# A change to a kernel

A Trainium2 kernel in raw Bass. Each change is traced through the code before it is run; then its result is given, and at the end why.

## The inputs

From the reference program:

~~~python
kernel_name = 'mk_seq_postln_d1_jaxref_r4_1978d0'
~~~

The reference program's inputs, by name, type and shape:

~~~text
L0_attn_x: float32 [4, 1024, 256]
L0_attn_Wq: float32 [256, 256]
L0_attn_Wk: float32 [256, 256]
L0_attn_Wv: float32 [256, 256]
L0_attn_Wfc: float32 [256, 256]
L0_ffn_router_weight: float32 [32, 256]
L0_ffn_router_bias: float32 [32]
L0_ffn_gate_w: float32 [32, 128, 256]
L0_ffn_up_w: float32 [32, 128, 256]
L0_ffn_down_w: float32 [32, 256, 128]
L0_ffn_shared_gate_w: float32 [256, 256]
L0_ffn_shared_up_w: float32 [256, 256]
L0_ffn_shared_down_w: float32 [256, 256]
~~~

## The kernel

This version passes the check below. Parts that the changes do not touch are left out, as marked.

~~~python
from contextlib import ExitStack
import concourse.bass as bass
from concourse import mybir
F32 = mybir.dt.float32
BF16 = mybir.dt.bfloat16
U32 = mybir.dt.uint32
I32 = mybir.dt.int32
ALU = mybir.AluOpType
ACT = mybir.ActivationFunctionType
AX = mybir.AxisListType.X
P = 128
NTOK, DM = 4096, 256
NT = NTOK // P
KC = DM // P
NH = 16
HD = DM // NH
NE, EI = 32, 128
TOPK, NGROUP = 4, 4
GSZ = NE // NGROUP
SHI = 256
SCALE = 2.5
EPS = 1e-5
CT = 512
CH = NTOK // CT
TPC = CT // P
SLOT = 8
GRP = CT // SLOT
QB, KB = 2, 4
HALF = 2
# ... lines 30 to 38 stand in the diff
assert NE == 1 << EBITS
SLOTS = 2 * P
PADS = SLOTS + SLOTS // QUAD
REGION = NTOK + P
XROWS = NE * REGION + QUAD * P
NOWHERE = 1 << 18
# ... lines 45 to 50 stand in the diff
    q_slots = nc.dram_tensor("q_slots", [CH, SLOT, DM, GRP], F32).ap()
    k_slots = nc.dram_tensor("k_slots", [CH, SLOT, DM, GRP], F32).ap()
    v_slots = nc.dram_tensor("v_slots", [CH, SLOT, DM, GRP], F32).ap()
    o_slots = nc.dram_tensor("o_slots", [CH, SLOT, DM, GRP], F32).ap()
    with ExitStack() as ctx:
# ... lines 56 to 61 left out
        def over(tensor, at, *shape):
            size = 1
            for n in shape:
                size *= n
            part = tensor[:, at:at + size]
            if len(shape) == 2:
                return part.rearrange("p (a b) -> p a b", a=shape[0])
            if len(shape) == 3:
                return part.rearrange("p (a b c) -> p a b c", a=shape[0], b=shape[1])
            return part
        wqkv_sb = sb("wqkv_sb", [P, KC, 3 * DM])
        wfc_sb = sb("wfc_sb", [P, KC, DM])
        wr_sb = sb("wr_sb", [P, KC, NE])
        bias_sb = sb("bias_sb", [P, NE])
        wsgu_sb = sb("wsgu_sb", [P, KC, 2 * SHI])
        wsd_sb = sb("wsd_sb", [P, SHI // P, DM])
        wgu_sb = sb("wgu_sb", [P, NE * KC * 2 * EI])
        wd_sb = sb("wd_sb", [P, NE * DM])
        prod = sb("prod", [P, 25 * DM])
        ident = sb("ident", [P, P])
# ... lines 82 to 91 left out
        t2_mask = sb("t2_mask", [P, 2])
# ... lines 93 to 95 left out
        PTx = over(wgu_sb, 10240, HALF, 4 * SUP, 2 * NH)
        soft = over(wgu_sb, 12288, HALF, 512)
        expd = over(wgu_sb, 13312, HALF, 512)
        PT = over(wgu_sb, 14336, HALF, 512)
        O_sb = over(wgu_sb, 15360, HD * GRP)
        xT_sb = [over(wd_sb, i * 1024, KC, CT) for i in range(2)]
        QT = over(wd_sb, 2048, KC, CT)
        KT = over(wd_sb, 3072, KC, CT)
        VT = over(wd_sb, 4096, KC, CT)
        OT = [over(wd_sb, 5120 + i * 1024, KC, CT) for i in range(2)]
# ... lines 106 to 113 stand in the diff
        psum_row = sb("psum_row", [P, HALF, 4 * SUP])
        prec = sb("prec", [P, HALF, 4 * SUP])
        stats = sb("stats", [P, TPC, 6])
        mvt = sb("mvt", [P, TPC, 2])
# ... lines 118 to 123 stand in the diff
        sig = sb("sig", [P, TPC, NE])
# ... lines 125 to 163 left out
        before = sb("before", [1, SLOTS // QUAD], U32)
# ... lines 165 to 173 left out
        ws = [over(prod, 8 * DM + 4 * ROW + 8 * P + i * 2 * KC * 2 * EI, 2, KC * 2 * EI) for i in range(2)]
        zt = [over(wgu_sb, i * TPC * TOPK * DM, TPC * TOPK, DM).rearrange("p (t k) c -> p t k c", k=TOPK)
# ... lines 176 to 182 stand in the diff
        y_ready res_ready st mvs veps_ready rstd_ready x1_ready
        x1T_ps x1T_copied logits_ready eneg_ready gu_ready th_ready gth_ready hs_ready sd_ready sx_ready
# ... lines 185 to 189 left out
        S = {name: sem(name) for name in SEMS}
# ... lines 191 to 197 left out
        NSMALL = 5 * 16
        NCONST = 13
# ... lines 200 to 214 left out
        def fill_padding(eng, first, last, filled):
            with eng.Fori(first, last) as e:
                row = eng.value_load(tab[0:1, bass.ds(e + PADS, 1)], min_val=0, max_val=XROWS - P)
# ... lines 218 to 223 stand in the diff
                if n >= 2:
                    sp.wait_ge(S["proj_ready"], 6 * (n - 1))
                sp.dma_start(xT_sb[n % 2][:, :, :], xT[n * P:(n + 1) * P, :].rearrange("p (k t) -> p k t", k=KC))\
                    .then_inc(xT_loaded[n % 2], 16)
            def load_x(n):
                if n >= 2:
                    sp.wait_ge(S["res_ready"], 2 * (n - 1))
                sp.dma_start(x_sb[n % 2][:, :, :],
                             x[n * CT:(n + 1) * CT, :].rearrange("(k p) c -> p k c", p=P))\
                    .then_inc(x_loaded[n % 2], 16)
            def write_slots(dram, tensor, n, done, landed):
                sp.wait_ge(S["evac"], 6 * n + done)
                for hh in range(KC):
                    sp.dma_start(slot_rows(dram, n)[hh * P:(hh + 1) * P],
                                 tensor[:, hh, :].rearrange("p (t g) -> p t g", t=SLOT))\
                        .then_inc(landed, 16)
            def write_v(n):
                sp.wait_ge(S["evac"], 6 * n + 6)
                for hh in range(KC):
                    for t in range(2):
                        sp.dma_start(v_slots[n].rearrange("(c t) r g -> t r c g", t=2)[t, hh * P:(hh + 1) * P],
                                     VT[:, hh, t * 256:(t + 1) * 256].rearrange("p (c g) -> p c g", c=4))\
                            .then_inc(S["v_wr"], 16)
            def read_q(n):
                sp.wait_ge(S["q_wr"], 32 * (n + 1))
                if n:
                    sp.wait_ge(S["s_ready"], 2 * n)
                rows = q_slots[n].rearrange("t (d h) g -> (t d) (h g)", d=HD)
                for half in range(QB):
                    sp.dma_start(Q2[half * 64:(half + 1) * 64, half * 1024:(half + 1) * 1024],
                                 rows[half * 64:(half + 1) * 64, :]).then_inc(S["q_rd"], 16)
            def read_k(n):
                sp.wait_ge(S["k_wr"], 32 * (n + 1))
                rows = k_slots[n].rearrange("t (d h) g -> (t d) (h g)", d=HD)
                for t in range(SLOT):
                    sp.dma_start(K2[t * HD:(t + 1) * HD, (t % KB) * 1024:(t % KB + 1) * 1024],
                                 rows[t * HD:(t + 1) * HD, :]).then_inc(S["k_rd"], 16)
            def read_v(n):
                sp.wait_ge(S["v_wr"], 64 * (n + 1))
                if n:
                    sp.wait_ge(S["o_ready"], 2 * n)
                rows = v_slots[n].rearrange("t (j d) g -> (t j) (d g)", d=HD)
                for c in range(KB):
                    sp.dma_start(V2[c * 32:(c + 1) * 32, c * 1024:(c + 1) * 1024],
                                 rows[c * 32:(c + 1) * 32, :]).then_inc(S["v_rd"], 16)
            def write_o(n):
                sp.wait_ge(S["o_copied"], 2 * (n + 1))
                sp.dma_start(o_slots[n].rearrange("t (h d) g -> (t h) (d g)", d=HD), O_sb).then_inc(S["o_wr"], 16)
            def read_o(n):
                sp.wait_ge(S["o_wr"], 16 * (n + 1))
                if n >= 2:
                    sp.wait_ge(S["y_ready"], 2 * (n - 1))
                for hh in range(KC):
                    sp.dma_start(OT[n % 2][:, hh, :].rearrange("p (t g) -> p t g", t=SLOT),
                                 slot_rows(o_slots, n)[hh * P:(hh + 1) * P]).then_inc(S["o_rd"], 16)
            load_xT(0)
            sp.dma_start(wqkv_sb[:, :, :], wqkv).then_inc(S["qkv_w"], 16)
            load_xT(1)
            for dst, src in ((wfc_sb[:, :, :], wfc), (wr_sb[:, :, :], wr), (wsgu_sb[:, :, :], wsgu),
# ... lines 283 to 318 stand in the diff
            fill_padding(sp, FILL_ACT, FILL_SP, S["filled_sp"])
            for i in range(TPC):
                sp.wait_ge(scattered[i], 16 * TOPK * CH)
            sp.wait_ge(S["filled_act"], 16 * FILL_ACT)
            sp.wait_ge(S["filled_sp"], 16 * (FILL_SP - FILL_ACT))
            sp.wait_ge(S["filled_pool"], 16 * (NE - FILL_SP))
# ... lines 325 to 349 left out
        def _(pool):
# ... lines 351 to 369 left out
            pool.affine_select(out=ident[:, :], in_=ident[:, :], compare_op=ALU.is_equal, fill=0.0,
                               base=0, pattern=[[-1, P]], channel_multiplier=1).then_inc(S["consts"], 1)
            pool.affine_select(out=before_b[:, :], in_=before_b[:, :], compare_op=ALU.is_gt, fill=0.0,
                               base=0, pattern=[[1, P]], channel_multiplier=-1).then_inc(S["consts"], 1)
            pool.iota(pad_rows[:, ID:ID + 1], [[0, 1]], base=NOWHERE, channel_multiplier=1,
                      allow_small_or_imprecise_dtypes=True).then_inc(S["consts"], 1)
            pool.memset(ranks_sb[:, TPC, :], 0.0).then_inc(S["consts"], 1)
            assert NCONST == 13
            pool.wait_ge(S["masks"], 4)
# ... lines 379 to 392 stand in the diff
                    pool.wait_ge(S["staged"], TPC * e + i + 1)
                    for k in range(TOPK):
                        pool.indirect_dma_start(
# ... lines 396 to 410 stand in the diff
                wait_apart(pool, S["ids_ready"], pair * 2 + par + 1)
                wait_apart(pool, S["cy_copied"], pair * 2 + par + 1)
# ... lines 413 to 435 left out
        def _(act):
            act.wait_ge(S["consts"], NCONST)
# ... lines 438 to 469 stand in the diff
                    act.wait_ge(S["o_ready"], 2 * p + hf + 1)
                    if p and hf == 0:
                        act.wait_ge(S["o_wr"], 16 * p)
                    to = O_sb.rearrange("p (d c f i) -> p f i c d", d=HD, c=4, f=HALF)
# ... lines 474 to 508 stand in the diff
            def copy_xT(n, par):
# ... lines 510 to 512 left out
                act.activation(xtT[par][:, :], banks[2][:, :], ACT.Copy).then_inc(S["cX_copied"], 1)
            def copy_y(n, par, old):
# ... lines 515 to 518 left out
                for j in range(2):
                    last = act.activation(y_sb[par][:, j, :], banks[6 + par][:, j * DM:(j + 1) * DM], ACT.Copy,
                                          scale=kept[par][:, j, 1:2])
# ... lines 522 to 535 left out
            for g in range(CH):
# ... lines 537 to 539 left out
                for t in range(TPC):
                    last = act.activation(o2[g % 2][:, t, :],
# ... lines 542 to 547 left out
            for i in range(2):
                act.wait_ge(stored[i], 16 * (CH // 2))
        @block.tensor
        def _(pe):
            pe.wait_ge(S["qkv_w"], 16)
            def mm(dst, lhsT, rhs, k, n):
# ... lines 554 to 562 stand in the diff
                                  OT[b % 2][:, k, i * P:(i + 1) * P], wfc_sb[:, k, :], k, KC)
                    if i % 2:
                        last.then_inc(S["y_ready"], 1)
            q_cols = Q2.rearrange("p (m g) -> p m g", g=GRP)
            k_cols = K2.rearrange("p (m g) -> p m g", g=GRP)
            v_cols = V2.rearrange("p (m g) -> p m g", g=GRP)
# ... lines 569 to 578 stand in the diff
                            g = c * 2 * SUP + hf * SUP + i
# ... lines 580 to 602 stand in the diff
                    for k in range(TOPK):
                        pe.matmul(ranks[:, i, :], before_b[:, :], onehot[:, i, k, :], start=False, stop=False)
                for i in range(TPC):
                    n = TPC - i
                    for k in range(TOPK):
                        last = pe.matmul(ranks[:, i + 1:, :], ones_b[:, :],
                                         onehot[:, i, k, :].unsqueeze(1).broadcast_to([P, n, NE]),
                                         start=False, stop=(i == TPC - 1 and k == TOPK - 1))
# ... lines 611 to 618 stand in the diff
                    for k in range(KC):
                        last = mm(banks[j % 2][:, :], wqkv_sb[:, k, j * P:(j + 1) * P], xT_sb[a % 2][:, k, :], k, KC)
# ... lines 621 to 633 stand in the diff
                                q = 2 * half + tb
                                at = 4 * i + 2 * tb + half
                                last = mm(banks[4 + hf][32 * q:32 * (q + 1), i * 64:(i + 1) * 64],
                                          PTx[:, hf, at, :],
                                          v_cols[:, :, q * 2 * SUP + hf * SUP + i], 0, 1)
# ... lines 639 to 694 stand in the diff
                if not (isinstance(n, int) and n < 1):
                    pe.wait_ge(S["cX_copied"], n)
                for j in range(2):
                    for k in range(KC):
                        c = (j * KC + k) * P
                        last = pe.transpose(banks[2][:, c:c + P], xt[par][:, j, k * P:(k + 1) * P], ident[:, :])
                last.then_inc(S["cX_ps"], 1)
            word = [None]
            def pairs(quad, par, has_prev, has_next):
# ... lines 704 to 712 left out
                for j in range(2):
                    for u in range(2):
                        for k in range(KC):
                            c = (j * KC + k) * P
                            w = (2 * k + u) * EI
                            last = mm(banks[par][:, (2 * u + j) * P:(2 * u + j + 1) * P],
# ... lines 719 to 745 left out
        def _(dve):
# ... lines 747 to 750 left out
            dve.tensor_scalar(lower[:, :], lower[:, :], 0.0, None, ALU.is_gt).then_inc(S["masks"], 1)
# ... lines 752 to 754 left out
            dve.tensor_copy(t2_mask[:, 1:2], bit_u[:, :]).then_inc(S["masks"], 1)
            dve.wait_ge(S["masks"], 3)
            dve.tensor_scalar(t2_mask[:, 0:1], t2_mask[:, 1:2], -1.0, 1.0, ALU.mult, ALU.add).then_inc(S["masks"], 1)
# ... lines 758 to 761 left out
            def residual(b):
                dve.wait_ge(x_loaded[b % 2], 16 * (b // 2 + 1))
                for pair in range(2):
                    dve.wait_ge(S["y_ready"], 2 * b + pair + 1)
                    dve.tensor_tensor(res[:, 2 * pair:2 * pair + 2, :], x_sb[b % 2][:, 2 * pair:2 * pair + 2, :],
                                      banks[pair][:, :].rearrange("p (i c) -> p i c", c=DM), ALU.add)\
                        .then_inc(S["res_ready"], 1)
                for i in range(TPC):
                    if i % 2 == 0:
                        dve.wait_ge(S["res_ready"], 2 * b + i // 2 + 1)
                    dve.bn_stats(stats[:, i, :], res[:, i, :]).then_inc(S["st"], 1)
                for i in range(TPC):
                    dve.wait_ge(S["st"], TPC * b + i + 1)
                    dve.bn_aggr(mvt[:, i, :], stats[:, i, :]).then_inc(S["mvs"], 1)
                dve.wait_ge(S["mvs"], TPC * (b + 1))
# ... lines 777 to 786 stand in the diff
            def spread(tensor, hf):
                return tensor[:, hf, :].unsqueeze(2).broadcast_to([P, 4 * SUP, NH])
            def parts(tensor, hf):
                return tensor[:, hf, :].rearrange("p (i j) -> p i j", j=NH)
            def shift(p, hf):
                dve.wait_ge(S["s_ready"], 2 * p + hf + 1)
                dve.tensor_reduce(smax[:, hf, :], score_view(hf), AX, ALU.max).then_inc(S["smax"], 1)
                dve.wait_ge(S["smax"], 2 * p + hf + 1)
                dve.tensor_tensor(parts(soft, hf), score_view(hf), spread(smax, hf), ALU.subtract)\
                    .then_inc(S["qk_shift"], 1)
            def weights(p, hf):
                dve.wait_ge(S["exp_ready"], 2 * p + hf + 1)
                dve.tensor_reduce(psum_row[:, hf, :], parts(expd, hf), AX, ALU.add).then_inc(S["p_sum"], 1)
# ... lines 800 to 804 left out
                dve.wait_ge(S["p_norm"], 2 * p + hf + 1)
# ... lines 806 to 823 stand in the diff
                                  ranks_sb[:, 0:TPC, :].unsqueeze(2).broadcast_to([P, TPC, TOPK, NE]), ALU.mult)\
                    .then_inc(S["rk"], 1)
                dve.wait_ge(S["rk"], RK * e + 2)
                dve.tensor_reduce(rank[:, :, :], wsel[:, :, :, :], AX, ALU.add).then_inc(S["rk"], 1)
                dve.wait_ge(S["rk"], RK * e + 3)
                for i in range(TPC):
                    if e:
                        dve.wait_ge(scattered[i], 16 * TOPK * e)
                dve.scalar_tensor_tensor(out=pos[:, :, :], in0=bidx[:, :, 0:TOPK], scalar=float(REGION),
                                         in1=rank[:, :, :], op0=ALU.mult, op1=ALU.add).then_inc(S["pos_ready"], 1)
            def gated(b, f):
                dve.wait_ge(S["th_ready"], 2 * b + f + 1)
                dve.scalar_tensor_tensor(out=th[:, f, :], in0=th[:, f, :], scalar=1.0, in1=banks[GB[f]][:, :],
                                         op0=ALU.add, op1=ALU.mult).then_inc(S["gth_ready"], 1)
                dve.wait_ge(S["gth_ready"], 2 * b + f + 1)
                if b and f == 0:
# ... lines 840 to 852 stand in the diff
                at(dve.reciprocal(sig[:, :, :].rearrange("p t e -> p (t e)"), eneg1[:, :]))
                after()
# ... lines 855 to 872 left out
                at(dve.tensor_tensor(beats[:, :, :, :].rearrange("p t g h -> p (t g h)"),
                                     beats[:, :, :, :].rearrange("p t g h -> p (t g h)"),
# ... lines 875 to 893 stand in the diff
                                  bidx[:, :, 0:TOPK].unsqueeze(3).broadcast_to([P, TPC, TOPK, NE]),
# ... lines 895 to 907 left out
                if b:
                    dve.wait_ge(S["staged"], TPC * b)
                dve.scalar_tensor_tensor(out=idw[:, :, :, 1], in0=w4[:, :, :], scalar=SCALE / 2,
                                         in1=wrec[:, :].unsqueeze(2).broadcast_to([P, TPC, TOPK]),
# ... lines 912 to 932 stand in the diff
                return ins.then_inc(S["b"], 1)
            def after():
                dve.wait_ge(S["b"], steps[0])
            dve.wait_ge(S["rk"], RK * (CH - 1) + 1)
# ... lines 937 to 956 left out
            after()
            at(dve.scalar_tensor_tensor(out=slot_row[:, 0:2], in0=slot_e[:, :], scalar=float(REGION),
# ... lines 959 to 964 stand in the diff
            at(dve.tensor_copy(pack[0][:, :], experts[:, :, QUAD - 1]))
            at(dve.tensor_tensor(tab[0:1, PADS:PADS + NE], region0[0:1, :], ranks_sb[0:1, TPC, :], ALU.add))
# ... lines 967 to 980 left out
            after()
# ... lines 982 to 987 stand in the diff
                if not (isinstance(n, int) and n < 2):
                    dve.wait_ge(S["kept"], n - 1)
                dve.tensor_copy(meta[par][:, :, :], xt[par][:, :, ID:ID + 2]).then_inc(S["cmeta"], 1)
            def copy_weights(n, par, quad, slot):
# ... lines 992 to 994 left out
                for j in range(2):
                    last = dve.tensor_copy(ws[par][:, j, :],
# ... lines 997 to 1059 left out
            for g in range(CH + 2):
                if chunk(g):
                    add_picks(g)
                if chunk(g - 2):
# ... lines 1064 to 1070 stand in the diff
           L0_ffn_router_bias, L0_ffn_gate_w, L0_ffn_up_w, L0_ffn_down_w, L0_ffn_shared_gate_w,
# ... lines 1072 to 1085 left out
    ins = {
# ... lines 1087 to 1107 left out
~~~

## The check

Each version is built for the chip and then run in the instruction-level simulator with its race detector on. The run must end, and the outputs must be finite and agree with the reference within bounds. A version can fail by a data race, a semaphore race, a deadlock, NaN or inf, wrong values, a read of memory that it has not written, or a refusal by the build. The simulator fills memory that was never written with NaN and refuses most reads of bytes that still belong to an earlier tile. The race detector takes semaphore waits and drains, with what follows from them, as order. Queue order serves between TensorE's matmuls and transposes, except in the row-tile case below; on another engine it does not order a compute instruction's write after an earlier compute instruction's read, whatever the distance. It also counts as data races, when nothing orders them, two engines on one PSUM bank and 32-partition quadrant, reads included; two matmuls from different row tiles of one tiling mode into one bank and quadrant; and two Pool instructions in which different Q7 cores both read or both write the same 16 partitions, the cores being counted from each operand's start partition. A wait on an engine's compute instruction covers its earlier compute instructions. Most reads of SBUF or PSUM bytes last written under another tensor's name are refused, padding included.

## Change 1, to the kernel above

~~~diff
--- before.py
+++ after.py
@@ -30,9 +30,12 @@
 SUP = GRP // 4 // HALF
 ZWAYS = 4
 GB = (2, 0)
+RING = 4
+GATES_AT = {0: 2, 1: 4, 2: 6, 3: 7}
+DOWN_AT = {0: 3, 1: 5, 2: 7, 3: 8}
 ROW = DM + 8
 ID, WT = DM, DM + 1
-FILL_ACT, FILL_SP = 10, 20
+FILL_ACT, FILL_SP = 8, 23
 QUAD = 4
 MAXTILES = NTOK * TOPK // P + NE - 1
 EBITS = 5
@@ -45,6 +48,10 @@
 assert MAXTILES + QUAD <= SLOTS
 def chunk(n):
     return 0 <= n < CH
+def gates_before(step):
+    return sum(at < step for at in GATES_AT.values())
+def downs_until(step):
+    return sum(at <= step for at in DOWN_AT.values())
 def build(nc, xT, x, wqkv, wfc, wr, rbias, wsgu, wsd, wgu, wd, out):
     xs = nc.dram_tensor("expert_rows", [XROWS, ROW], F32).ap()
     z = nc.dram_tensor("pick_rows", [TOPK * NTOK, DM], F32).ap()
@@ -106,8 +113,7 @@
         WD_EARLY, GU_EARLY = 5120 // DM, 6144 // (KC * 2 * EI)
         x_sb = [over(prod, i * 1024, TPC, DM) for i in range(2)]
         res = over(prod, 2048, TPC, DM)
-        x1 = [over(prod, 3072 + i * 1024, TPC, DM) for i in range(2)]
-        x1T_sb = over(prod, 5120, KC, CT)
+        x1T = [over(wd_sb, 7168, KC, CT)] + [over(prod, 3328 + i * 1024, KC, CT) for i in range(RING - 1)]
         th = sb("th", [P, 2, CT])
         hsT = sb("hsT", [P, 2, CT])
         smax = sb("smax", [P, HALF, 4 * SUP])
@@ -118,6 +124,7 @@
         vepst = sb("vepst", [P, TPC])
         rstdt = sb("rstdt", [P, TPC])
         sx = sb("sx", [P, NT * DM])
+        x1 = [over(sx, b * TPC * DM, TPC, DM) for b in range(CH)]
         stage = sb("stage", [P, TPC, TOPK, ROW])
         eneg = sb("eneg", [P, TPC * NE])
         eneg1 = sb("eneg1", [P, TPC * NE])
@@ -176,7 +183,7 @@
               for i in range(ZWAYS)]
         o2 = [over(wd_sb, i * TPC * DM, TPC, DM) for i in range(2)]
         banks = [bank(f"bank{i}") for i in range(8)]
-        tr_ps = banks[3]
+        tr_ps = banks[7]
         SEMS = """xT_loaded0 xT_loaded1 x_loaded0 x_loaded1 qkv_w small_w big_w consts pads cast zeros bits masks
         q_wr k_wr v_wr o_wr q_rd k_rd v_rd o_rd
         proj_ready evac s_ready smax qk_shift exp_ready p_sum p_rec p_norm pT ptx_ready o_ready o_copied
@@ -218,6 +225,8 @@
                 eng.dma_start(xs[bass.ds(row, P), :], pad_rows[:, :]).then_inc(filled, 16)
         def slot_rows(dram, n):
             return dram[n].rearrange("t r g -> r t g")
+        def turn_bank(b):
+            return 2 if b < CH - 1 else 4
         @block.sync
         def _(sp):
             def load_xT(n):
@@ -283,36 +292,48 @@
                              (wsd_sb[:, :, :], wsd), (bias_sb[:, :], rbias)):
                 sp.dma_start(dst, src).then_inc(S["small_w"], 16)
             sp.wait_ge(S["zeros"], 3)
-            for s in range(CH + 2):
-                a, p, q = s, s - 1, s - 2
-                if s == CH:
+            write_slots(q_slots, QT, 0, 2, S["q_wr"])
+            write_slots(k_slots, KT, 0, 4, S["k_wr"])
+            read_q(0)
+            read_k(0)
+            write_v(0)
+            load_xT(2)
+            write_slots(q_slots, QT, 1, 2, S["q_wr"])
+            write_slots(k_slots, KT, 1, 4, S["k_wr"])
+            write_v(1)
+            load_xT(3)
+            for s in range(CH + 1):
+                a = s + 2
+                if chunk(s):
+                    read_v(s)
+                if chunk(s - 1):
+                    write_o(s - 1)
+                    read_o(s - 1)
+                if chunk(s):
+                    load_x(s)
+                if chunk(s + 1):
+                    read_q(s + 1)
+                    read_k(s + 1)
+                if chunk(a):
+                    write_slots(q_slots, QT, a, 2, S["q_wr"])
+                    write_slots(k_slots, KT, a, 4, S["k_wr"])
+                    write_v(a)
+                    if chunk(a + 2):
+                        load_xT(a + 2)
+                if s == CH - 2:
                     sp.wait_ge(S["v_wr"], 64 * CH)
                     sp.wait_ge(S["proj_ready"], 6 * CH)
                     sp.dma_start(wd_sb[:, 0:WD_EARLY * DM], wd[:, 0:WD_EARLY * DM]).then_inc(S["big_w"], 16)
-                    sp.wait_ge(S["s_ready"], 2 * CH)
-                    width = GU_EARLY * KC * 2 * EI
-                    sp.dma_start(wgu_sb[:, 0:width], wgu[:, 0:width]).then_inc(S["big_w"], 16)
-                if chunk(q):
-                    write_o(q)
-                if chunk(p):
-                    read_v(p)
-                if chunk(q):
-                    read_o(q)
-                    load_x(q)
-                if chunk(a):
-                    write_slots(q_slots, QT, a, 2, S["q_wr"])
-                    write_slots(k_slots, KT, a, 4, S["k_wr"])
-                    read_q(a)
-                    read_k(a)
-                    write_v(a)
-                    if chunk(a + 2):
-                        load_xT(a + 2)
+            sp.wait_ge(S["s_ready"], 2 * CH)
+            width = GU_EARLY * KC * 2 * EI
+            sp.dma_start(wgu_sb[:, 0:width], wgu[:, 0:width]).then_inc(S["big_w"], 16)
             sp.wait_ge(S["o_ready"], 2 * CH)
             sp.wait_ge(S["o_rd"], 32 * CH)
             half = (GU_EARLY + 10) * KC * 2 * EI
             sp.dma_start(wgu_sb[:, width:half], wgu[:, width:half]).then_inc(S["big_w"], 16)
             sp.dma_start(wgu_sb[:, half:], wgu[:, half:]).then_inc(S["big_w"], 16)
             sp.wait_ge(S["y_ready"], 2 * CH)
+            sp.wait_ge(S["gu_ready"], 2 * (RING + 1))
             sp.dma_start(wd_sb[:, WD_EARLY * DM:NE * DM], wd[:, WD_EARLY * DM:NE * DM])\
                 .then_inc(S["big_w"], 16)
             quads = n_quads(sp)
@@ -379,14 +400,6 @@
             def invert(b):
                 pool.wait_ge(S["veps_ready"], b + 1)
                 pool.tensor_tensor(rstdt[:, :], vepst[:, :], neg_half[:, :], ALU.pow).then_inc(S["rstd_ready"], 1)
-            def expand(p, hf):
-                pool.wait_ge(S["pT"], 2 * p + hf + 1)
-                if p:
-                    pool.wait_ge(S["o_ready"], 2 * p - 1 + hf)
-                for t2 in range(QB):
-                    pool.tensor_scalar(PTx[:, hf, :, t2 * NH:(t2 + 1) * NH],
-                                       PT[:, hf, :].rearrange("p (i m) -> p i m", m=NH),
-                                       t2_mask[:, t2:t2 + 1], None, ALU.mult).then_inc(S["ptx_ready"], 1)
             def scatter_rows(e):
                 pool.wait_ge(S["pos_ready"], e + 1)
                 for i in range(TPC):
@@ -396,15 +409,11 @@
                             xs, bass.IndirectOffsetOnAxis(ap=pos[:, i, k:k + 1], axis=0),
                             stage[:, i, k, :], None, bounds_check=XROWS - 1,
                             oob_is_err=False).then_inc(scattered[i], 16)
-            for s in range(CH + 4):
-                p, b, e = s - 1, s - 3, s - 4
-                if chunk(p):
-                    for hf in range(HALF):
-                        expand(p, hf)
-                if chunk(b):
-                    invert(b)
-                if chunk(e):
-                    scatter_rows(e)
+            for s in range(CH + 2):
+                if chunk(s - 1):
+                    invert(s - 1)
+                if chunk(s - 2):
+                    scatter_rows(s - 2)
             quads = n_quads(pool)
             fill_padding(pool, FILL_SP, NE, S["filled_pool"])
             def scatter_y(pair, par):
@@ -438,32 +447,39 @@
             for i in range(QUAD):
                 act.dma_start(xs[NE * REGION + i * P:NE * REGION + (i + 1) * P, :], pad_rows[:, :])\
                     .then_inc(S["pads"], 16)
-            def exponents(p):
-                for hf in range(HALF):
-                    act.wait_ge(S["qk_shift"], 2 * p + hf + 1)
-                    act.activation(expd[:, hf, :], soft[:, hf, :], ACT.Exp, scale=HD ** -0.5)\
-                        .then_inc(S["exp_ready"], 1)
-            def stage_rows(e):
+            def exponents(p, hf):
+                act.wait_ge(S["qk_shift"], 2 * p + hf + 1)
+                act.activation(expd[:, hf, :], soft[:, hf, :], ACT.Exp, scale=HD ** -0.5)\
+                    .then_inc(S["exp_ready"], 1)
+            def expand(p, hf):
+                act.wait_ge(S["pT"], 2 * p + hf + 1)
+                if p:
+                    act.wait_ge(S["o_ready"], 2 * p - 1 + hf)
+                for t2 in range(QB):
+                    act.activation(PTx[:, hf, :, t2 * NH:(t2 + 1) * NH],
+                                   PT[:, hf, :].rearrange("p (i m) -> p i m", m=NH),
+                                   ACT.Copy, scale=t2_mask[:, t2:t2 + 1]).then_inc(S["ptx_ready"], 1)
+            def stage_rows(e, tiles):
                 act.wait_ge(S["x1_ready"], TPC * (e + 1))
                 act.wait_ge(S["idw_ready"], 2 * e + 2)
-                for i in range(TPC):
+                for i in tiles:
                     if e:
                         act.wait_ge(scattered[i], 16 * TOPK * e)
                     act.activation(stage[:, i, :, 0:DM],
-                                   x1[e % 2][:, i, :].unsqueeze(1).broadcast_to([P, TOPK, DM]), ACT.Copy)
+                                   x1[e][:, i, :].unsqueeze(1).broadcast_to([P, TOPK, DM]), ACT.Copy)
                     act.activation(stage[:, i, :, ID:ID + 2], idw[:, i, :, :], ACT.Copy).then_inc(S["staged"], 1)
-            def evacuate(a):
-                for j, (dst, landed) in enumerate(((QT, "q_wr"), (QT, "q_wr"), (KT, "k_wr"), (KT, "k_wr"))):
-                    act.wait_ge(S["proj_ready"], 6 * a + j + 1)
+            def evacuate(a, j):
+                act.wait_ge(S["proj_ready"], 6 * a + j + 1)
+                if j < 4:
+                    dst, landed = ((QT, "q_wr"), (KT, "k_wr"))[j // 2]
                     if a and j % 2 == 0:
                         act.wait_ge(S[landed], 32 * a)
                     act.activation(dst[:, j % 2, :], banks[j % 2][:, :], ACT.Copy).then_inc(S["evac"], 1)
-                for j in range(2):
-                    act.wait_ge(S["proj_ready"], 6 * a + j + 5)
-                    if a and j == 0:
+                else:
+                    if a and j == 4:
                         act.wait_ge(S["v_wr"], 64 * a)
-                    act.activation(VT[:, j, :].rearrange("p (s q g) -> p s q g", s=SLOT, q=4),
-                                   banks[j][:, :].rearrange("p (q s g) -> p s q g", s=SLOT, q=4),
+                    act.activation(VT[:, j - 4, :].rearrange("p (s q g) -> p s q g", s=SLOT, q=4),
+                                   banks[j - 4][:, :].rearrange("p (q s g) -> p s q g", s=SLOT, q=4),
                                    ACT.Copy).then_inc(S["evac"], 1)
             def copy_o(p):
                 for hf in range(HALF):
@@ -474,35 +490,61 @@
                     act.activation(to[:, hf, :, :, :],
                                    banks[4 + hf][:, :].rearrange("p (i c d) -> p i c d", c=4, d=HD), ACT.Copy)\
                         .then_inc(S["o_copied"], 1)
-            def shared_inputs(b):
+            def router_inputs(b):
                 for k in range(KC):
                     act.wait_ge(S["x1T_ps"], KC * b + k + 1)
-                    if b:
-                        act.wait_ge(S["gu_ready"], 2 * b)
-                    act.activation(x1T_sb[:, k, :], banks[2 + k][:, :], ACT.Copy).then_inc(S["x1T_copied"], 1)
+                    if b >= RING:
+                        act.wait_ge(S["gu_ready"], 2 * (b - RING + 1))
+                    act.activation(x1T[b % RING][:, k, :], banks[turn_bank(b) + k][:, :], ACT.Copy)\
+                        .then_inc(S["x1T_copied"], 1)
                 act.wait_ge(S["logits_ready"], b + 1)
                 if b:
                     act.wait_ge(S["onehot_ready"], b)
-                act.activation(eneg[:, :], banks[6][:, 0:TPC * NE], ACT.Exp, scale=-1.0).then_inc(S["eneg_ready"], 1)
-                for f in range(2):
-                    act.wait_ge(S["gu_ready"], 2 * b + f + 1)
-                    if b:
-                        act.wait_ge(S["hs_ready"], 2 * b - 1 + f)
-                    act.activation(th[:, f, :], banks[GB[f]][:, :], ACT.Tanh, scale=0.5).then_inc(S["th_ready"], 1)
-            for s in range(CH + 4):
-                a, p, q, b, e = s, s - 1, s - 2, s - 3, s - 4
-                if s == 1:
-                    evacuate(a)
-                if chunk(p):
-                    exponents(p)
-                if chunk(q):
-                    copy_o(q)
-                if chunk(e):
-                    stage_rows(e)
-                if chunk(a) and s != 1:
-                    evacuate(a)
-                if chunk(b):
-                    shared_inputs(b)
+                act.activation(eneg[:, :], banks[7][:, 0:TPC * NE], ACT.Exp, scale=-1.0)\
+                    .then_inc(S["eneg_ready"], 1)
+            def half_tanh(n, f):
+                act.wait_ge(S["gu_ready"], 2 * n + f + 1)
+                if n:
+                    act.wait_ge(S["hs_ready"], 2 * n - 1 + f)
+                act.activation(th[:, f, :], banks[GB[f]][:, :], ACT.Tanh, scale=0.5).then_inc(S["th_ready"], 1)
+            act.wait_ge(S["masks"], 4)
+            for a in range(2):
+                for j in range(6):
+                    evacuate(a, j)
+            for s in range(CH):
+                if chunk(s + 2):
+                    evacuate(s + 2, 0)
+                exponents(s, 0)
+                if chunk(s + 2):
+                    evacuate(s + 2, 1)
+                exponents(s, 1)
+                if chunk(s + 2):
+                    for j in range(2, 5):
+                        evacuate(s + 2, j)
+                expand(s, 0)
+                if chunk(s + 2):
+                    evacuate(s + 2, 5)
+                expand(s, 1)
+                if chunk(s - 2):
+                    stage_rows(s - 2, range(TPC))
+                copy_o(s)
+                if chunk(s - 1):
+                    router_inputs(s - 1)
+                for n, at in GATES_AT.items():
+                    if at == s:
+                        half_tanh(n, 0)
+                        half_tanh(n, 1)
+            stage_rows(CH - 2, range(2))
+            half_tanh(4, 0)
+            router_inputs(CH - 1)
+            half_tanh(4, 1)
+            stage_rows(CH - 2, range(2, TPC))
+            half_tanh(5, 0)
+            stage_rows(CH - 1, range(TPC))
+            half_tanh(5, 1)
+            for n in range(6, CH):
+                half_tanh(n, 0)
+                half_tanh(n, 1)
             act.wait_ge(S["tab_ready"], 1)
             fill_padding(act, 0, FILL_ACT, S["filled_act"])
             quads = n_quads(act)
@@ -554,9 +596,11 @@
                 return pe.matmul(dst, lhsT, rhs, start=(k == 0), stop=(k == n - 1))
             def out_project(b):
                 pe.wait_ge(S["o_rd"], 32 * (b + 1))
-                pe.wait_ge(S["evac"], 6 * min(b + 3, CH))
+                pe.wait_ge(S["evac"], 6 * min(b + 4, CH))
                 if b:
-                    pe.wait_ge(S["hs_ready"], 2 * b)
+                    pe.wait_ge(S["res_ready"], 2 * b)
+                if gates_before(b + 1):
+                    pe.wait_ge(S["hs_ready"], 2 * gates_before(b + 1))
                 for i in range(TPC):
                     for k in range(KC):
                         last = mm(banks[i // 2][:, (i % 2) * DM:(i % 2 + 1) * DM],
@@ -569,10 +613,12 @@
             def score(p):
                 pe.wait_ge(S["q_rd"], 32 * (p + 1))
                 pe.wait_ge(S["k_rd"], 128 * (p + 1))
-                if p >= 1:
+                if p:
                     pe.wait_ge(S["qk_shift"], 2 * p)
-                if p >= 3:
-                    pe.wait_ge(S["hs_ready"], 2 * (p - 2) - 1)
+                if p >= 2:
+                    pe.wait_ge(S["x1T_copied"], KC * (p - 1))
+                if gates_before(p):
+                    pe.wait_ge(S["hs_ready"], 2 * gates_before(p) - 1)
                 for hf in range(HALF):
                     for i in range(SUP):
                         for c in range(4):
@@ -580,23 +626,25 @@
                             last = mm(banks[2 + hf][32 * c:32 * (c + 1), i * 64:(i + 1) * 64],
                                       q_cols[:, :, g], k_cols[:, :, g], 0, 1)
                     last.then_inc(S["s_ready"], 1)
-            def shared_down(e):
-                pe.wait_ge(S["hs_ready"], 2 * (e + 1))
-                if e:
-                    pe.wait_ge(S["sx_ready"], 2 * e)
-                pe.wait_ge(S["eneg_ready"], e + 1)
+            def shared_down(n):
+                pe.wait_ge(S["hs_ready"], 2 * (n + 1))
+                if n:
+                    pe.wait_ge(S["sx_ready"], 2 * n)
+                if n in DOWN_AT:
+                    pe.wait_ge(S["o_copied"], 2 * DOWN_AT[n])
+                else:
+                    pe.wait_ge(S["x1T_copied"], KC * CH)
                 for i in range(TPC):
                     for k in range(2):
-                        last = mm(banks[7 - i // 2][:, (i % 2) * DM:(i % 2 + 1) * DM],
+                        last = mm(banks[4 + i // 2][:, (i % 2) * DM:(i % 2 + 1) * DM],
                                   hsT[:, k, i * P:(i + 1) * P], wsd_sb[:, k, :], k, 2)
                     if i % 2:
                         last.then_inc(S["sd_ready"], 1)
             def count_picks(e):
                 pe.wait_ge(S["onehot_ready"], e + 1)
-                pe.wait_ge(S["o_copied"], 2 * min(e + 2, CH - 1) + 1)
                 if e:
                     pe.wait_ge(S["rk"], RK * e - (RK - 1))
-                ranks = banks[4][:, 0:(TPC + 1) * NE].rearrange("p (i e) -> p i e", e=NE)
+                ranks = banks[6][:, 0:(TPC + 1) * NE].rearrange("p (i e) -> p i e", e=NE)
                 pe.matmul(ranks, ident[:, :],
                           ranks_sb[:, TPC, :].unsqueeze(1).broadcast_to([P, TPC + 1, NE]), start=True, stop=False)
                 for i in range(TPC):
@@ -611,8 +659,10 @@
                 last.then_inc(S["rank_ready"], 1)
             def project(a):
                 pe.wait_ge(xT_loaded[a % 2], 16 * (a // 2 + 1))
-                if a >= 3:
-                    pe.wait_ge(S["res_ready"], 2 * (a - 2))
+                if a >= 4:
+                    pe.wait_ge(S["res_ready"], 2 * (a - 3))
+                if gates_before(a - 2):
+                    pe.wait_ge(S["hs_ready"], 2 * gates_before(a - 2))
                 for j in range(6):
                     if 6 * a + j >= 2:
                         pe.wait_ge(S["evac"], 6 * a + j - 1)
@@ -621,13 +671,12 @@
                     last.then_inc(S["proj_ready"], 1)
             def weigh(p):
                 pe.wait_ge(S["v_rd"], 64 * (p + 1))
-                e = p - 3
+                if downs_until(p):
+                    pe.wait_ge(S["sx_ready"], 2 * downs_until(p))
                 for hf in range(HALF):
                     pe.wait_ge(S["ptx_ready"], 4 * p + 2 * (hf + 1))
                     if p:
                         pe.wait_ge(S["o_copied"], 2 * p - 1 + hf)
-                    if chunk(e) and hf == 0:
-                        pe.wait_ge(S["rk"], RK * e + 1)
                     for i in range(SUP):
                         for tb in range(2):
                             for half in range(2):
@@ -639,56 +688,84 @@
                     last.then_inc(S["o_ready"], 1)
             def turn(b):
                 pe.wait_ge(S["x1_ready"], TPC * (b + 1))
-                pe.wait_ge(S["qk_shift"], 2 * min(b + 3, CH))
-                if b:
-                    pe.wait_ge(S["hs_ready"], 2 * b)
+                if b < CH - 1:
+                    pe.wait_ge(S["qk_shift"], 2 * (b + 2))
+                else:
+                    pe.wait_ge(S["o_copied"], 2 * CH)
+                    pe.wait_ge(S["sx_ready"], 2 * downs_until(CH))
                 for k in range(KC):
                     for i in range(TPC):
-                        last = pe.transpose(banks[2 + k][:, i * P:(i + 1) * P], x1[b % 2][:, i, k * P:(k + 1) * P],
-                                            ident[:, :])
+                        last = pe.transpose(banks[turn_bank(b) + k][:, i * P:(i + 1) * P],
+                                            x1[b][:, i, k * P:(k + 1) * P], ident[:, :])
                     last.then_inc(S["x1T_ps"], 1)
-            def gates(b):
+            def logits(b):
                 pe.wait_ge(S["x1T_copied"], KC * (b + 1))
                 if b:
-                    pe.wait_ge(S["sx_ready"], 2 * b)
+                    pe.wait_ge(S["eneg_ready"], b)
                 for i in range(TPC):
                     for k in range(KC):
-                        last = mm(banks[6][:, i * NE:(i + 1) * NE], x1T_sb[:, k, i * P:(i + 1) * P], wr_sb[:, k, :],
-                                  k, KC)
+                        last = mm(banks[7][:, i * NE:(i + 1) * NE],
+                                  x1T[b % RING][:, k, i * P:(i + 1) * P], wr_sb[:, k, :], k, KC)
                 last.then_inc(S["logits_ready"], 1)
-                pe.wait_ge(S["evac"], 6 * min(b + 4, CH))
-                for f in range(2):
-                    for u in range(2):
-                        at = u * SHI + f * P
-                        for k in range(KC):
-                            last = mm(banks[GB[f] + u][:, :], wsgu_sb[:, k, at:at + P], x1T_sb[:, k, :], k, KC)
-                    last.then_inc(S["gu_ready"], 1)
-            for s in range(CH + 4):
-                a, p, q, b, e = s, s - 1, s - 2, s - 3, s - 4
-                if s == 1:
-                    pe.wait_ge(S["consts"], NCONST)
-                    pe.wait_ge(S["small_w"], NSMALL)
-                if s == 1:
-                    project(a)
-                if chunk(p):
-                    score(p)
-                if chunk(q):
-                    weigh(q)
-                if chunk(b):
-                    out_project(b)
-                if chunk(e):
-                    shared_down(e)
-                    count_picks(e)
-                if chunk(a) and s != 1:
-                    project(a)
-                if chunk(b):
-                    turn(b)
-                    gates(b)
+            def half_gates(n, f):
+                if f == 0:
+                    pe.wait_ge(S["x1T_copied"], KC * GATES_AT.get(n, CH - 1))
+                else:
+                    pe.wait_ge(S["res_ready"], 2 * GATES_AT.get(n, CH))
+                if n:
+                    pe.wait_ge(S["hs_ready"], 2 * n - 1 + f)
+                if n == CH - 1:
+                    pe.wait_ge(S["x1T_copied"], KC * CH)
+                for u in range(2):
+                    at = u * SHI + f * P
+                    for k in range(KC):
+                        last = mm(banks[GB[f] + u][:, :], wsgu_sb[:, k, at:at + P], x1T[n % RING][:, k, :], k, KC)
+                last.then_inc(S["gu_ready"], 1)
+            project(0)
+            project(1)
+            pe.wait_ge(S["consts"], NCONST)
+            pe.wait_ge(S["small_w"], NSMALL)
+            for s in range(CH):
+                score(s)
+                for n, at in DOWN_AT.items():
+                    if at == s:
+                        shared_down(n)
+                if chunk(s + 2):
+                    project(s + 2)
+                if chunk(s - 1):
+                    out_project(s - 1)
+                if chunk(s - 2):
+                    count_picks(s - 2)
+                weigh(s)
+                if chunk(s - 1):
+                    turn(s - 1)
+                    logits(s - 1)
+                for n, at in GATES_AT.items():
+                    if at == s:
+                        half_gates(n, 0)
+                        half_gates(n, 1)
+            out_project(CH - 1)
+            shared_down(3)
+            count_picks(CH - 2)
+            half_gates(4, 0)
+            turn(CH - 1)
+            logits(CH - 1)
+            half_gates(4, 1)
+            shared_down(4)
+            half_gates(5, 0)
+            count_picks(CH - 1)
+            half_gates(5, 1)
             pe.wait_ge(S["b"], BSTEPS)
             for c in range(4):
                 last = pe.transpose(tr_ps[0:1, c * P:(c + 1) * P], slot_row[:, c:c + 1], ident[:, :])
             last.then_inc(S["tabT"], 1)
+            shared_down(5)
+            for n in range(6, CH):
+                half_gates(n, 0)
+                half_gates(n, 1)
+                shared_down(n)
             pe.wait_ge(S["big_w"], 16 * NBIG)
+            pe.wait_ge(S["hs_ready"], 2 * CH)
             quads = n_quads(pe)
             def transposes(n, par, quad):
                 pe.wait_ge(xt_loaded[par], quad * 32 + 32)
@@ -777,10 +854,8 @@
                 dve.tensor_scalar(vepst[:, :], mvt[:, :, 1], EPS, None, ALU.add).then_inc(S["veps_ready"], 1)
             def normalise(b):
                 dve.wait_ge(S["rstd_ready"], b + 1)
-                if b >= 2:
-                    dve.wait_ge(S["staged"], TPC * (b - 1))
                 for i in range(TPC):
-                    dve.tensor_scalar(x1[b % 2][:, i, :], res[:, i, :], mvt[:, i, 0:1], rstdt[:, i:i + 1],
+                    dve.tensor_scalar(x1[b][:, i, :], res[:, i, :], mvt[:, i, 0:1], rstdt[:, i:i + 1],
                                       ALU.subtract, ALU.mult).then_inc(S["x1_ready"], 1)
             def score_view(hf):
                 return banks[2 + hf][:, :].rearrange("p (i j) -> p i j", j=NH)
@@ -806,18 +881,17 @@
                 if p:
                     dve.wait_ge(S["ptx_ready"], 4 * p - 2 + 2 * hf)
                 dve.transpose(PT[:, hf, :], soft[:, hf, :]).then_inc(S["pT"], 1)
-            def add_shared(e):
+            def add_shared(n):
+                dve.wait_ge(S["staged"], TPC * (n + 1))
                 for pair in range(2):
-                    dve.wait_ge(S["sd_ready"], 2 * e + pair + 1)
-                    at = (TPC * e + 2 * pair) * DM
-                    dve.tensor_tensor(sx[:, at:at + 2 * DM].rearrange("p (i c) -> p i c", c=DM),
-                                      x1[e % 2][:, 2 * pair:2 * pair + 2, :],
-                                      banks[7 - pair][:, :].rearrange("p (i c) -> p i c", c=DM), ALU.add)\
+                    dve.wait_ge(S["sd_ready"], 2 * n + pair + 1)
+                    dve.tensor_tensor(x1[n][:, 2 * pair:2 * pair + 2, :], x1[n][:, 2 * pair:2 * pair + 2, :],
+                                      banks[4 + pair][:, :].rearrange("p (i c) -> p i c", c=DM), ALU.add)\
                         .then_inc(S["sx_ready"], 1)
             def place(e):
                 dve.wait_ge(S["rank_ready"], e + 1)
                 dve.tensor_copy(ranks_sb[:, :, :],
-                                banks[4][:, 0:(TPC + 1) * NE].rearrange("p (i e) -> p i e", e=NE))\
+                                banks[6][:, 0:(TPC + 1) * NE].rearrange("p (i e) -> p i e", e=NE))\
                     .then_inc(S["rk"], 1)
                 dve.wait_ge(S["rk"], RK * e + 1)
                 dve.tensor_tensor(wsel[:, :, :, :], onehot[:, :, :, :],
@@ -840,13 +914,13 @@
                     dve.wait_ge(S["sd_ready"], 2 * b)
                 dve.scalar_tensor_tensor(out=hsT[:, f, :], in0=th[:, f, :], scalar=0.5, in1=banks[GB[f] + 1][:, :],
                                          op0=ALU.mult, op1=ALU.mult).then_inc(S["hs_ready"], 1)
-            def route(b):
-                done = [0]
-                def at(ins):
-                    done[0] += 1
-                    return ins.then_inc(S["route"], 1)
-                def after():
-                    dve.wait_ge(S["route"], b * ROUTE + done[0])
+            done = [0]
+            def at(ins):
+                done[0] += 1
+                return ins.then_inc(S["route"], 1)
+            def after():
+                dve.wait_ge(S["route"], done[0])
+            def rank_groups(b):
                 dve.wait_ge(S["eneg_ready"], b + 1)
                 at(dve.tensor_scalar(eneg1[:, :], eneg[:, :], 1.0, None, ALU.add))
                 after()
@@ -875,19 +949,18 @@
                                      ties[:, :, :, :].rearrange("p t g h -> p (t g h)"), ALU.add))
                 after()
                 at(dve.tensor_reduce(grank[:, :], beats[:, :, :, :].rearrange("p t g h -> p (t g) h"), AX, ALU.add))
-                gated(b, 0)
                 after()
                 at(dve.scalar_tensor_tensor(out=masked[:, :].rearrange("p (g e) -> p g e", e=GSZ),
                                             in0=grank[:, :].unsqueeze(2).broadcast_to([P, TPC * NGROUP, GSZ]),
                                             scalar=2.0, in1=sfc[:, :].rearrange("p (g e) -> p g e", e=GSZ),
                                             op0=ALU.is_lt, op1=ALU.mult))
+            def pick(b):
                 after()
                 for i in range(TPC):
                     at(dve.max(best[:, i, :], masked[:, i * NE:(i + 1) * NE]))
                 after()
                 for i in range(TPC):
                     at(dve.max_index(bidx[:, i, :], best[:, i, :], masked[:, i * NE:(i + 1) * NE]))
-                gated(b, 1)
                 after()
                 dve.tensor_tensor(onehot[:, :, :, :],
                                   iota_e[:, :].unsqueeze(1).unsqueeze(1).broadcast_to([P, TPC, TOPK, NE]),
@@ -912,21 +985,39 @@
                                          op0=ALU.mult, op1=ALU.mult).then_inc(S["idw_ready"], 1)
                 dve.tensor_scalar(idw[:, :, :, 0], outid[:, :, :], float(b * CT * TOPK), None, ALU.add)\
                     .then_inc(S["idw_ready"], 1)
-                assert done[0] == ROUTE
-            for s in range(CH + 4):
-                p, b, e = s - 1, s - 3, s - 4
-                if chunk(p):
-                    for hf in range(HALF):
-                        shift(p, hf)
-                        weights(p, hf)
-                if chunk(b):
-                    residual(b)
-                if chunk(e):
-                    add_shared(e)
-                    place(e)
-                if chunk(b):
-                    normalise(b)
-                    route(b)
+            for s in range(CH):
+                shift(s, 0)
+                shift(s, 1)
+                weights(s, 0)
+                weights(s, 1)
+                if chunk(s - 2):
+                    pick(s - 2)
+                if chunk(s - 1):
+                    residual(s - 1)
+                    normalise(s - 1)
+                if chunk(s - 2):
+                    place(s - 2)
+                for n, when in DOWN_AT.items():
+                    if when == s:
+                        add_shared(n)
+                if chunk(s - 1):
+                    rank_groups(s - 1)
+                for n, when in GATES_AT.items():
+                    if when == s:
+                        gated(n, 0)
+                        gated(n, 1)
+            pick(CH - 2)
+            residual(CH - 1)
+            normalise(CH - 1)
+            add_shared(3)
+            place(CH - 2)
+            gated(4, 0)
+            rank_groups(CH - 1)
+            gated(4, 1)
+            pick(CH - 1)
+            add_shared(4)
+            gated(5, 0)
+            place(CH - 1)
             steps = [0]
             def at(ins):
                 steps[0] += 1
@@ -959,6 +1050,7 @@
                                         in1=slot_k[:, :], op0=ALU.mult, op1=ALU.add))
             at(dve.tensor_scalar(slot_row[:, 2:4], slot_e[:, :], float(NE - 1), None, ALU.min))
             assert steps[0] == BSTEPS
+            gated(5, 1)
             dve.wait_ge(S["tabT"], 1)
             at(dve.tensor_copy(tab[0:1, 0:SLOTS], tr_ps[0:1, 0:SLOTS]))
             experts = tr_ps[0:1, SLOTS:2 * SLOTS].rearrange("p (q j) -> p q j", j=QUAD)
@@ -982,6 +1074,11 @@
             at(dve.tensor_tensor(tab_u[:, SLOTS + 1:PADS], before[:, 1:], packed[:, 1:], ALU.bitwise_or))
             after()
             dve.memset(quadf[:, :], 0.0).then_inc(S["tab_ready"], 1)
+            add_shared(5)
+            for n in range(6, CH):
+                gated(n, 0)
+                gated(n, 1)
+                add_shared(n)
             quads = n_quads(dve)
             def copy_meta(n, par, quad):
                 dve.wait_ge(xt_loaded[par], quad * 32 + 32)
@@ -1064,7 +1161,6 @@
                     scale_mean(g - 2)
                 if chunk(g - 1):
                     moments(g - 1)
-ROUTE = 39
 RK = 3
 BSTEPS = 13
 def kernel(L0_attn_x, L0_attn_Wq, L0_attn_Wk, L0_attn_Wv, L0_attn_Wfc, L0_ffn_router_weight,
~~~

### Trace

1. Hunks in order.
- Constants RING, GATES_AT, DOWN_AT; FILL_ACT 8, FILL_SP 23; two counting helpers.
- x1T becomes four slots: wd_sb 7168, prod 3328, 4352 and 5376. x1 moves into sx.
- tr_ps moves from bank 3 to bank 7. turn_bank is 2, or 4 for the last chunk.
- The sync loop is reordered, with projections two chunks ahead; the late wd load gains a gu_ready wait.
- Pool loses expand, which goes to ACT. ACT gets split evacuate, exponents and half_tanh.
- PE: logits in bank 7, ranks in bank 6, shared_down in banks 4 and 5, gates in 2,3 and 0,1, and a hand-written tail.
- DVE: in-place add_shared, route split into rank_groups and pick, cumulative `done`, a new order, ROUTE dropped.

2. Space. x1T[0] covers wd_sb 7168..8191 of 8192 and OT ends at 7167. The prod slots cover 3328..6399 of 25*256 = 6400, above res, which ends at 3071. x1[7] ends at 8191 of sx's 8192. No allocation grows.

3. Does a large load overwrite live data? The early wd load covers 0..5119 at s=6. By then read_q(7) and read_k(7) have waited for q_wr and k_wr 256, and v_wr 512 and proj_ready 48 are waited: xT_sb, QT, KT and VT are finished. The late load hits OT (y_ready 16) and x1T[0], last read by gates n=4; gu_ready 2*(4+1) = 10 covers both halves. The first wgu part, 0..6143, waits s_ready 16; the rest waits o_ready 16 and o_rd 256.

4. Ring reuse. router_inputs(b) waits gu_ready 2*(b-3): b=4 wants 2 (gates 0, PE s=2), b=6 wants 6 (gates 2, s=6), b=7 wants 8 (gates 3, s=7). Each precedes its need, and logits(b-4) is earlier on PE. In the expert phase ws starts at prod 4128. DVE writes it after gated(7,1), so after gates 7. Slot 1 (3328..4351) is last read by half_gates(5,1), before tabT and hence before tab_ready. PE also waits hs_ready 16 before the expert transposes.

5. Banks 0 and 1. At s=3, project(5) waits res_ready 4, freeing out_project(1), and hs_ready 2, freeing gates 0. out_project(2) waits evac 36, all of project(5), and res_ready 4. At s=4, half_gates(1,1) waits res_ready 8. At s=7, out_project(6) waits evac 48. half_gates(4,1) waits res_ready 16 through the default CH.

6. Banks 2 and 3. score(3) waits qk_shift 6, x1T_copied 4 (turn(1)) and hs_ready 1 (gates 0, f=0). turn(2) waits qk_shift 8, so score(3) has been consumed. half_gates(1,0) at s=4 waits x1T_copied 8, which is turn(3). In the tail (4,0) waits x1T_copied 14 and hs_ready 7. Later gates wait hs_ready 2n-1+f, the previous use of the same pair.

7. Banks 4 and 5. shared_down(0) at s=3 waits o_copied 6; weigh(3) waits sx_ready 2. shared_down(3) waits o_copied 16, turn(7) waits sx_ready 8, and shared_down(4) waits x1T_copied 16 and sx_ready 8. No two users overlap.

8. Banks 6 and 7. count_picks(e) waits rk 3e-2, the copy of place(e-1). logits(b) waits eneg_ready b. tr_ps is written after `b` reaches 13, which DVE signals after passing eneg_ready 8 in rank_groups(7). Its readers finish before tab_ready.

9. In-place x1. add_shared(n) overwrites x1[n]. ACT's read is covered by staged 4(n+1). PE's transposes are covered by sd_ready, signalled later on the same engine. The result is still x1 plus shared, in the same sx columns.

10. expand on ACT. It waits pT 2p+hf+1 and o_ready 2p-1+hf; `act.wait_ge(S["masks"], 4)` covers t2_mask. Two increments per hf match PE's 4p+2(hf+1). Copy with a [P,1] scale is the form copy_y uses. The Trainium skill, on ScalarE activations, allows a per-partition pointer scale.

11. Does splitting shift from weights leave soft unordered? shift(p,0) rewrites soft[0], read by the transpose of p-1. That transpose signals pT, ACT signals ptx_ready, weigh(p-1) waits on it, and PE later signals s_ready(p), awaited by shift. expd is read before waited increments and is covered too. psum_row and smax follow the same chain.

12. Route buffers. sig and masked live from rank_groups(b) to pick(b), with only pick(b-1) before that, so nothing overwrites them. `after()` waits the cumulative count, and pick opens with one. bidx, read by place(b-1), is rewritten in pick(b) after the waits in rank_groups(b). pick waits staged 4b before idw. The later rebinding of `at` happens after place(7); gated and add_shared do not use it, and the DVE loops name their variable `when`.

13. Could different DMAs meet one wait? write_v(1) needs evac 12, and evacuate(1,4) had waited v_wr 64, so read_v(0)'s wait is already met by the first four. write_v(s+2) follows read_v(s) likewise. read_q(s+1) waits s_ready after score passed q_rd. read_o(b+1) depends on weigh(b+1), which follows out_project(b)'s wait. scattered[i] for chunk e is issued only after staged for e, which needs the previous count.

14. Cycles, middle trip s=5. SP finishes write_o(4), read_o(4), load_x(5) (res_ready 8), then read_q(6) after score(5). PE: score, shared_down(1) (hs_ready 4 from s=4), project(7), out_project(4) (evac 48). ACT reaches evacuate(7,5) after expand(5,0), which needs only weights(5,0). count_picks(3) needs pick(3), after weights; weigh(5) needs add_shared(1), whose predecessors residual(4) and place(3) have inputs issued earlier on PE. invert(4) follows scatter_rows(2) on Pool, already supplied. No cycle.

15. Tail. stage_rows(6) tiles 0,1, then tanh(4,0), router_inputs(7), tanh(4,1), tiles 2,3. DVE's pick(7) needs staged 28 after gated(4,1), which ACT supplies. add_shared(4) gets shared_down(4). PE then runs half_gates(5,0), needing hs_ready 9, count_picks(7), half_gates(5,1). place(7) needs scatter(6), supplied. gated(5,1) comes after the thirteen `b` steps, so PE's wait for 13 is free. shared_down(5) and chunks 6, 7 alternate with add_shared in matching order.

16. Fill counts are 8, 15 and 9, summing to 32; the waits use the same constants. hsT is protected by sd_ready 2n, and th by hs_ready 2n-1+f.

17. The riskiest new access is slot 0 of x1T under the late wd load, closed by gu_ready 10. The next is x1 overwritten in place, closed by staged and sd_ready. Unprinted aliases in prod are the remaining doubt. The forecast is a pass.

Verdict before the run: it passes the check (chance of passing: 85 in 100).

### Result

The version passed the check. It also gave the right result on a Trainium2 chip.

## Why change 1 passed

A near version failed with a data race:

~~~text
PsumBankConflict: PSUM bank conflict (core 0): PE WRITE(bank6) and the earlier DVE READ(bank6) both use PSUM bank 6, partitions 0-31, and nothing orders them: the earlier instruction is DVE instruction #116 and engine PE is only synchronized with DVE instructions through #115.
Prior Instruction I-4518 : DVE TensorCopy wait:S[rank_ready]>=1 out=[dt.float32@ranks_sb_set:[[160, 128], [1, 160]]] in=[dt.float32@bank6_set:[[512, 128], [1, 160]]]  update:S[rk]++1
[cut]
~~~

From that version to this one:

~~~diff
--- before.py
+++ after.py
@@ -501,5 +501,5 @@
                 if b:
                     act.wait_ge(S["onehot_ready"], b)
-                act.activation(eneg[:, :], banks[6][:, 256:256 + TPC * NE], ACT.Exp, scale=-1.0)\
+                act.activation(eneg[:, :], banks[7][:, 0:TPC * NE], ACT.Exp, scale=-1.0)\
                     .then_inc(S["eneg_ready"], 1)
             def half_tanh(n, f):
@@ -705,5 +705,5 @@
                 for i in range(TPC):
                     for k in range(KC):
-                        last = mm(banks[6][:, 256 + i * NE:256 + (i + 1) * NE],
+                        last = mm(banks[7][:, i * NE:(i + 1) * NE],
                                   x1T[b % RING][:, k, i * P:(i + 1) * P], wr_sb[:, k, :], k, KC)
                 last.then_inc(S["logits_ready"], 1)
~~~

The tight place is `logits(s - 1)`, issued on PE after `count_picks(s - 2)`. At s=2, `logits(1)` waits x1T_copied 4 and eneg_ready 1. Its turn waited x1_ready 8, the last increment of `normalise(1)`. On DVE, `place(0)` comes next and copies the ranks out of bank 6, and none of those waits covers that copy.

What keeps it right is the destination `banks[7][:, i * NE:(i + 1) * NE]`, read back by ACT from `banks[7][:, 0:TPC * NE]`. Bank 7's earlier reader is ACT, covered by eneg_ready b; until the expert phase bank 6 holds only the ranks, guarded by rk 3e-2.

The near version put the logits at column 256 of bank 6. Its message names DVE #116, the TensorCopy waiting `S[rank_ready]>=1`, which is `place(0)`, with PE synchronized only through #115. That fits the last instruction of `normalise(1)`; the PE writer is cut from the message and is likely `logits(1)`.

The deciding rule is in the message and in the Trainium skill's PSUM page: two engines on one bank and 32-partition quadrant conflict, even on disjoint columns. The skill measured this as a real collision on trn2; the near version on a chip is not run.

The trace in hindsight. The forecast was right. Step 8 decided it: "count_picks(e) waits rk 3e-2" and "logits(b) waits eneg_ready b" are the two guards, the second sufficient only because ranks and logits have separate banks. The trace did not say that this separation matters, and step 17 ranked the ring slot and in-place x1 as riskier.

Recounted: the ws start at 4128, x1T ending at 6399, res_ready 4 and hs_ready 2 at `project(5)`, staged 28 for `pick(7)`, fills 8+15+9 = 32.

Steps 3 and 4 lean on left-out aliases and expert-phase writers. The result settles, for this run, the doubt about aliases in prod and the absence of a cycle argued in steps 14 and 15.

To carry over. When a reschedule places one engine's matmul output in a PSUM bank whose other columns a second engine reads, check that the matmul's waits cover that read itself; a wait on the reader's immediately preceding instruction does not.
